# A change to a kernel

A Trainium2 kernel in Tile for eight cores. Each change is traced through the code before it is run; then its result is given, and at the end why.

## The inputs

From the reference program:

~~~python
kernel_name = 'mk_seq_postln_d1_jaxref_r8_2b4ec6'
~~~

The reference program's inputs, by name, type and shape, before any split over the cores:

~~~text
L0_attn_hidden_states: bfloat16 [8, 1024, 128]
L0_attn_q_w: bfloat16 [1024, 128]
L0_attn_k_w: bfloat16 [256, 128]
L0_attn_v_w: bfloat16 [256, 128]
L0_attn_o_w: bfloat16 [128, 1024]
L0_attn_dw_r: bfloat16 [128, 1, 7]
L0_attn_pw_r: bfloat16 [128, 128]
L0_attn_dw_i: bfloat16 [128, 1, 7]
L0_attn_pw_i: bfloat16 [128, 128]
L0_attn_gate_w: bfloat16 [128, 128]
L0_attn_alpha_raw: bfloat16 [1]
L0_ffn_centroid: bfloat16 [8, 128]
L0_ffn_Wg: bfloat16 [8, 128, 342]
L0_ffn_bg: bfloat16 [8, 342]
L0_ffn_W1: bfloat16 [8, 128, 342]
L0_ffn_b1: bfloat16 [8, 342]
L0_ffn_W2: bfloat16 [8, 342, 128]
L0_ffn_b2: bfloat16 [8, 128]
~~~

## The kernel

This version passes the check below.

~~~python
import numpy as np
import ml_dtypes
import concourse.bass as bass
import concourse.tile as tile
from concourse import mybir
F32 = mybir.dt.float32
BF = mybir.dt.bfloat16
FH = mybir.dt.float16
ACT = mybir.ActivationFunctionType
OP = mybir.AluOpType
AX = mybir.AxisListType
CORES = ("core_a", "core_b", "hbm")
EPS = 1e-5
NE, D, HF = 8, 128, 342
NR = 22
HP = 16 * NR
class _Sched:
    LAT = {"PE": 195, "Act": 165, "DVE": 145, "Pool": 140}
    def __init__(self):
        self.t, self.banks = {}, {}
    def add(self, name, eng, dur, deps, emit, prio, bank=None, ready=None):
        self.t[name] = dict(eng=(eng,), dur={eng: dur}, deps=deps, emit=emit, prio=prio, bank=bank, ready=ready, flex=False)
    def flex(self, name, dur, deps, emit, prio):
        self.t[name] = dict(eng=tuple(dur), dur=dur, deps=deps, emit=emit, prio=prio, bank=None, ready=None, flex=True)
    def either(self, name, deps, emit, prio, pair):
        self.flex(name, {"DVE": 335, "Pool": 1107}, deps, emit, prio)
        self.t[name]["pair"] = pair
    def gate(self, k, deps, emit_v, emit_a, emit_m):
        self.t[f"t{k}"] = dict(eng=("DVE", "Act"), dur={"DVE": 663, "Act": 571}, deps=deps, emit=None, prio=50 + k, bank=None, ready=None, flex=False,
                               gate=(k, emit_v, emit_a, emit_m))
    def run(self):
        free = {e: 0 for e in ("PE", "Act", "DVE", "Pool")}
        done, end, log = {}, {}, []
        held = {b: None for b in self.banks}
        todo = dict(self.t)
        now = 0
        while todo:
            started = True
            while started:
                started = False
                for e in ("PE", "Act", "DVE", "Pool"):
                    if free[e] > now:
                        continue
                    best = None
                    for name, t in todo.items():
                        if e not in t["eng"]:
                            continue
                        deps = t["deps"]
                        g = t.get("gate")
                        if g is not None and e == "Act":
                            if free["DVE"] < now + 100 or any(x in todo and all(done.get(d, 1e9) <= now for d in todo[x]["deps"]) for x in self.silus):
                                continue
                            deps = deps[:1]
                        if any(done.get(d, 1e9) > now for d in deps):
                            continue
                        if t["bank"] is not None and not any(self._free(b, held, end, now) for b in held):
                            continue
                        if best is None or t["prio"] < todo[best]["prio"]:
                            best = name
                    if best is None:
                        continue
                    t = todo[best]
                    if t["prio"] >= 45 and any(
                        e in x["eng"] and x["prio"] < 45 and max((done.get(d, 1e9) for d in x["deps"]), default=0) < now + 0.6 * t["dur"][e] for x in todo.values()
                    ):
                        continue
                    todo.pop(best)
                    dur = t["dur"][e]
                    if "pair" in t and e == "DVE":
                        k = int(best[1:])
                        p = f"w{k ^ 1}"
                        if p in todo and all(done.get(d, 1e9) <= now for d in todo[p]["deps"]):
                            todo.pop(p)
                            dur = 602
                            end[p] = now + dur
                            done[p] = now + dur + self.LAT[e]
                            t = dict(t, flex=False, emit=t["pair"])
                    free[e] = now + dur
                    end[best] = now + dur
                    done[best] = now + (t["ready"] or dur) + self.LAT[e]
                    emit = t["emit"]
                    g = t.get("gate")
                    if g is not None:
                        k, ev, ea, em = g
                        if e == "DVE":
                            emit = ev
                            done[f"h{k}"] = done[best]
                        else:
                            emit = ea
                            todo[f"h{k}"] = dict(eng=("DVE", "Pool") if not self.pool_busy(done, todo, now) else ("DVE",), dur={"DVE": 335, "Pool": 1107}, deps=[best, f"s{k}"], emit=em,
                                                 prio=50 + k, bank=None, ready=None, flex=True)
                    if t["flex"]:
                        emit = (lambda f, e_: lambda: f(e_))(emit, e)
                    if t["bank"] is not None:
                        b = next(b for b in held if self._free(b, held, end, now))
                        held[b] = t["bank"]
                        emit = (lambda f, b_: lambda: f(b_))(emit, b)
                    log.append((now, len(log), emit))
                    started = True
            nxt = [v for v in free.values() if v > now] + [v for v in done.values() if v > now] + [v + 150 for v in end.values() if v + 150 > now]
            now = min(nxt)
        for _, _, emit in sorted(log, key=lambda x: x[:2]):
            emit()
    def pool_busy(self, done, todo, now):
        return done.get("WB0", 1e9) <= now
    def _free(self, b, held, end, now):
        need = self.banks[b] if held[b] is None else [held[b]]
        return all(end.get(n, 1e9) + 150 <= now for n in need)
    @property
    def silus(self):
        return [n for n in self.t if n[0] == "s" and n[1:].isdigit()]
def input_shard_spec():
    return {"L0_attn_hidden_states": (CORES, None, None)}
def _tables():
    t = np.arange(64)
    ang = 2 * np.pi * np.outer(np.arange(33), t) / 64
    fr, fi = np.cos(ang), -np.sin(ang)
    low = np.zeros((128, 2, 2, 4))
    high = np.zeros((128, 2, 2, 29))
    for c in range(2):
        rows = slice(64 * c, 64 * c + 64)
        for ri, f in enumerate((fr, fi)):
            low[rows, ri, c, :] = f[:4].T
            high[rows, ri, c, :] = f[4:].T
    low = low.reshape(128, 16)
    low_hi = low.astype(np.float16)
    low_lo = (low - low_hi.astype(np.float64)).astype(np.float16)
    f16 = lambda v: v.astype(np.float16)
    b16 = lambda v: v.astype(ml_dtypes.bfloat16).view(np.float16)
    eye = np.eye(128)
    tab1 = np.concatenate([low_hi, low_lo, f16(high.reshape(128, 116)), b16(eye)], 1)
    wt = np.full(33, 2.0)
    wt[0] = wt[32] = 1.0
    mr = wt[:, None] * np.cos(ang) / 64
    mi = -wt[:, None] * np.sin(ang) / 64
    mi[0] = mi[32] = 0.0
    mhigh = np.zeros((2, 2, 32, 2, 64))
    mlow = np.zeros((2, 16, 4, 16, 64))
    for ri, m in enumerate((mr, mi)):
        for c in range(2):
            mhigh[ri, c, :29, c, :] = 0.5 * m[4:]
        for n in range(16):
            mlow[ri, n, :, n, :] = m[:4]
    tab3 = np.concatenate([mhigh.reshape(128, 128), mlow.reshape(128, 1024)], 1).astype(np.float16)
    n_of = (np.arange(64) // 4)
    left = np.zeros((128, 128))
    right = np.zeros((128, 64))
    for n in range(16):
        left[n] = np.tile(n_of == n, 2)
        right[n] = np.where(n_of > n, -1e30, 0.0)
    tab2 = np.concatenate([f16(eye), b16(left), b16(right)], 1)
    return tab1, tab2, tab3
def kernel(tc, ins, outs):
    nc = tc.nc
    a = {k[len("L0_attn_"):]: v for k, v in ins.items() if k.startswith("L0_attn_")}
    m = {k[len("L0_ffn_"):]: v for k, v in ins.items() if k.startswith("L0_ffn_")}
    out = outs[0]
    tab1_np, tab2_np, tab3_np = _tables()
    tab1_d = nc.inline_tensor(tab1_np, name="tab1_c")
    tab2_d = nc.inline_tensor(tab2_np, name="tab2_c")
    tab3_d = nc.inline_tensor(tab3_np, name="tab3_c")
    with (
        tc.tile_pool(name="c", bufs=1) as cp,
        tc.tile_pool(name="w", bufs=4) as wp,
        tc.tile_pool(name="dr", bufs=1, space=bass.MemoryType.DRAM) as dp,
        tc.tile_pool(name="ps", bufs=1, space=bass.MemoryType.PSUM) as pp,
    ):
        def ct(shape, dt, name):
            return cp.tile(shape, dt, name=name)
        def bank(b, shape, dt, name):
            return pp.tile(shape, dt, name=name, tag=f"b{b}")
        warm = ct([128, 512], BF, "warm")
        nc.vector.memset(warm[:], 0.0)
        wps_ = bank(7, [128, 512], F32, "warmp")
        for _ in range(9):
            nc.tensor.matmul(wps_[:], lhsT=warm[:, 0:128], rhs=warm[:], start=True, stop=True)
        x_sb = ct([128, 8, 128], BF, "x_sb")
        xv = a["hidden_states"].rearrange("o (j p) c -> p (o j) c", p=128)
        tab1 = ct([128, 276], FH, "tab1")
        tab2 = ct([128, 320], FH, "tab2")
        tab3 = ct([128, 1152], FH, "tab3")
        qw = ct([128, 8, 128], BF, "qw")
        kw = ct([128, 2, 128], BF, "kw")
        vw = ct([128, 2, 128], BF, "vw")
        ow = ct([128, 1024], BF, "ow")
        sm = ct([128, 3, 128], BF, "sm")
        dw = ct([128, 2, 7], BF, "dw")
        al = ct([128, 1], BF, "al")
        cen = ct([8, 128], BF, "cen")
        bias = ct([128, 2, NR], BF, "bias")
        wg = ct([128, NE, HP], BF, "wg")
        w1 = ct([128, NE, HP], BF, "w1")
        w2 = ct([128, NR, 128], BF, "w2")
        nc.sync.dma_start(out=x_sb[:, 0:4], in_=xv[:, 0:4])
        nc.scalar.dma_start(out=tab1[:], in_=tab1_d[:, :])
        nc.gpsimd.dma_start(out=dw[:, 0], in_=a["dw_r"].rearrange("c o k -> c (o k)"))
        nc.gpsimd.dma_start(out=dw[:, 1], in_=a["dw_i"].rearrange("c o k -> c (o k)"))
        nc.sync.dma_start(out=x_sb[:, 4:8], in_=xv[:, 4:8])
        nc.scalar.dma_start(out=qw[:], in_=a["q_w"].rearrange("(p i) c -> p i c", i=8))
        nc.sync.dma_start(out=kw[:], in_=a["k_w"].rearrange("(p i) c -> p i c", i=2))
        nc.scalar.dma_start(out=tab2[:], in_=tab2_d[:, :])
        nc.sync.dma_start(out=vw[:], in_=a["v_w"].rearrange("(p i) c -> p i c", i=2))
        nc.gpsimd.dma_start(out=sm[:, 2], in_=a["gate_w"][:, :])
        nc.sync.dma_start(out=sm[:, 0], in_=a["pw_r"][:, :])
        nc.sync.dma_start(out=sm[:, 1], in_=a["pw_i"][:, :])
        nc.sync.dma_start(out=ow[:], in_=a["o_w"][:, :])
        nc.sync.dma_start(out=tab3[:], in_=tab3_d[:, :])
        nc.sync.dma_start(out=al[:], in_=a["alpha_raw"][:].partition_broadcast(128))
        nc.sync.dma_start(out=cen[:], in_=m["centroid"][:, :])
        eyeb, eyeh = tab1[:, 148:276].bitcast(BF), tab2[:, 0:128]
        mleft, mright = tab2[0:16, 128:256].bitcast(BF), tab2[0:16, 256:320].bitcast(BF)
        mhigh = tab3[:, 0:128]
        braw = ct([8, 2, HP], BF, "braw")
        nc.vector.memset(braw[:], 0.0)
        nc.vector.memset(braw[:, 0, HF:HF + 1], 32.0)
        nc.vector.memset(braw[:, 1, HF:HF + 1], 1 / 32)
        for i, k in enumerate(("bg", "b1")):
            nc.sync.dma_start(out=braw[:, i, 0:HF], in_=m[k][:, :])
        nc.vector.memset(w2[:, 12:NR], 0.0)
        nc.vector.memset(wg[:, :, HF:HP], 0.0)
        nc.vector.memset(w1[:, :, HF:HP], 0.0)
        for e0 in (0, 4):
            nc.sync.dma_start(out=wg[:, e0:e0 + 4, 0:HF], in_=m["Wg"][e0:e0 + 4].rearrange("e d h -> d e h"))
            nc.sync.dma_start(out=w1[:, e0:e0 + 4, 0:HF], in_=m["W1"][e0:e0 + 4].rearrange("e d h -> d e h"))
        hb = 15 * NR
        bd = dp.tile([2, NE, HP], BF, name="bd")
        for e in range(NE):
            nc.sync.dma_start(out=w2[16 * e:16 * e + 15].rearrange("q r d -> q (r d)"), in_=m["W2"][e, 0:hb].rearrange("(q r) d -> q (r d)", r=NR))
        w2v = w2[:].rearrange("(e q) r d -> e q r d", q=16)
        nc.sync.dma_start(out=w2v[:, 15, 0:HF - hb], in_=m["W2"][:, hb:HF])
        nc.sync.dma_start(out=w2v[:, 15, HF - hb], in_=m["b2"][:, :])
        xp = ct([128, 2, 16, 35], FH, "xp")
        y = ct([128, 2, 16, 32], FH, "y")
        ones = ct([128, 128], BF, "ones")
        epst = ct([128, 1], F32, "epst")
        nc.gpsimd.memset(xp[:, :, :, 0:6], 0.0)
        nc.gpsimd.memset(y[:, :, :, 29:32], 0.0)
        nc.gpsimd.memset(ones[:], 1.0)
        nc.gpsimd.memset(epst[:], EPS)
        eye2 = ct([128, 128], BF, "eye2")
        eyef = ct([128, 128], F32, "eyef")
        eyen = ct([128, 128], BF, "eyen")
        diag = ct([128, 2, 7, 128], BF, "diag")
        dwf = ct([128, 2, 7], F32, "dwf")
        x16 = ct([128, 2, 8, 8], FH, "x16")
        mean = ct([128, 8, 2, 2, 32], FH, "mean")
        def make_diag(ri):
            nc.gpsimd.tensor_tensor(out=diag[:, ri], in0=eyeb.unsqueeze(1).to_broadcast([128, 7, 128]),
                                    in1=dwf[:, ri].unsqueeze(2).to_broadcast([128, 7, 128]), op=OP.mult)
        def mm(out, lhsT, rhs, start=False, stop=True):
            nc.tensor.matmul(out, lhsT=lhsT, rhs=rhs, start=start, stop=stop, skip_group_check=True)
        ENG = mybir.EngineType
        with tc.manual_schedule(engines={ENG.PE, ENG.Activation, ENG.DVE, ENG.Pool}):
            ind = ct([32, 4, 128], BF, "ind")
            nc.gpsimd.tensor_copy(out=ind[:].rearrange("p j (e q) -> p (j e) q", q=16), in_=eyeb[0:32, 0:32].unsqueeze(2).to_broadcast([32, 32, 16]))
            nc.gpsimd.tensor_copy(out=dwf[:], in_=dw[:])
            make_diag(0)
            nc.vector.tensor_copy(out=eyef[:], in_=eyeb)
            nc.vector.tensor_scalar(out=eye2[:], in0=eyeb, scalar1=2.0, scalar2=None, op0=OP.mult)
            nc.vector.tensor_scalar(out=eyen[:], in0=eyeb, scalar1=-1.0, scalar2=None, op0=OP.mult)
            lowp = bank(6, [128, 8, 2, 8], F32, "lowp")
            for j in range(8):
                mm(lowp[:, j], x_sb[:, j], tab1[:, 0:16], start=(j == 0), stop=False)
                mm(lowp[:, j], x_sb[:, j], tab1[:, 16:32])
            lowv = lowp[:].rearrange("p j r t -> p r j t")
            xlh = ct([128, 2, 8, 8], BF, "xlh")
            xll = ct([128, 2, 8, 8], BF, "xll")
            xlh2 = xlh[:].rearrange("p r j t -> p (r j t)")
            xll2 = xll[:].rearrange("p r j t -> p (r j t)")
            nc.vector.tensor_copy(out=xlh[:], in_=lowv)
            nc.vector.tensor_sub(out=xll[:], in0=lowv, in1=xlh[:])
            qwT = ct([128, 8, 128], BF, "qwT")
            kwT = ct([128, 256], BF, "kwT")
            qwv = qwT[:].rearrange("c a (b q i) -> c i (a b) q", b=2, i=8)
            pk = bank(2, [128, 2, 128], BF, "pt_k")
            pts_q = [bank(half, [128, 4, 128], BF, f"pt_q{half}") for half in range(2)]
            for i in range(4):
                nc.tensor.transpose(pts_q[0][:, i], qw[:, i], eyeb)
            for i in range(2):
                nc.tensor.transpose(pk[:, i], kw[:, i], eyeb)
            for i in range(4):
                nc.tensor.transpose(pts_q[1][:, i], qw[:, 4 + i], eyeb)
            nc.vector.tensor_copy(out=qwv[:, 0:4], in_=pts_q[0][:].rearrange("c i (h q) -> c i h q", q=8))
            nc.scalar.copy(out=kwT[:].rearrange("c (p i) -> c i p", i=2), in_=pk[:])
            nc.scalar.copy(out=qwv[:, 4:8], in_=pts_q[1][:].rearrange("c i (h q) -> c i h q", q=8))
            nc.scalar.copy(out=x16[:], in_=lowv)
            for d2 in range(2):
                nc.gpsimd.tensor_copy(out=mean[:, :, d2], in_=x16[:, 0].rearrange("p j (c k) -> p j c k", c=2)[:, :, :, 0:1].to_broadcast([128, 8, 2, 32]))
            make_diag(1)
            hp = [bank(3 + b, [128, 2, 4, 58], F32, f"hp{b}") for b in range(2)]
            for j in range(8):
                mm(hp[j // 4][:, :, j % 4], x_sb[:, j], tab1[:, 32:148].rearrange("p (r c) -> p r c", r=2), start=(j % 4 == 0))
            for b, eng_copy in enumerate((nc.scalar.copy, nc.vector.tensor_copy)):
                eng_copy(out=xp[:, :, 8 * b:8 * b + 8, 6:35], in_=hp[b][:].rearrange("p r j (c l) -> p r (j c) l", c=2))
            qT = ct([128, 8, 128], F32, "qT")
            kT = ct([128, 4, 128], F32, "kT")
            kp = bank(2, [128, 4, 128], F32, "kp")
            for v in range(4):
                for lohi, xx in enumerate((xlh2, xll2)):
                    for half in range(2):
                        mm(kp[64 * half:64 * half + 64, v], kwT[:, 64 * v:64 * v + 64], xx, start=(v == 0 and lohi == 0), stop=(lohi == 1))
            nc.scalar.copy(out=kT[:], in_=kp[:])
            def q_mm(b):
                qp = bank(1 - b, [128, 4, 128], F32, f"qp{b}")
                for i in range(4):
                    mm(qp[:, i], qwT[:, 4 * b + i], xlh2, start=(i == 0), stop=False)
                    mm(qp[:, i], qwT[:, 4 * b + i], xll2)
                (nc.scalar.copy if b else nc.vector.tensor_copy)(out=qT[:, 4 * b:4 * b + 4], in_=qp[:])
            q_mm(0)
            q_mm(1)
            vwT = ct([128, 256], BF, "vwT")
            smT = ct([128, 3, 128], BF, "smT")
            owT = ct([128, 8, 128], BF, "owT")
            pts = bank(6, [128, 8, 128], BF, "pt_s")
            for i in (2, 0, 1):
                nc.tensor.transpose(pts[:, i], sm[:, i], eyeb)
            for i in range(2):
                nc.tensor.transpose(pts[:, 3 + i], vw[:, i], eyeb)
            nc.vector.tensor_copy(out=smT[:], in_=pts[:, 0:3])
            nc.scalar.copy(out=vwT[:].rearrange("c (p i) -> c i p", i=2), in_=pts[:, 3:5])
            S = [bank((5, 7)[par], [128, 8, 64], F32, f"S{par}") for par in range(2)]
            for par in range(2):
                mm(S[par][:], mleft, mright.unsqueeze(1).to_broadcast([16, 8, 64]), start=True, stop=False)
            for p in range(8):
                for par in range(2):
                    r = slice(64 * par, 64 * par + 64)
                    for ri in range(2):
                        c = slice(64 * ri, 64 * ri + 64)
                        mm(S[par][c, p], qT[r, p, c], kT[r, p // 2, c])
            tg = ct([128, 8, 128], FH, "tg")
            alp = ct([128, 1], F32, "alp")
            v16 = ct([128, 2, 256], FH, "v16")
            nm = [wp.tile([128, 8], BF, name=f"nm{par}", bufs=1) for par in range(2)]
            P16 = [wp.tile([128, 8, 64], FH, name=f"P16{par}", bufs=1) for par in range(2)]
            PT = [ct([128, 4, 128], FH, f"PT{par}") for par in range(2)]
            oT = ct([128, 2, 4, 128], FH, "oT")
            ht = ct([128, 8, 128], FH, "ht")
            A16 = ct([128, 128], FH, "A16")
            cpz, hh, zs = {}, {}, {}
            def gate_mm(b):
                gp = bank((2, 0)[b], [128, 4, 128], F32, f"gp{b}")
                for i in range(4):
                    mm(gp[:, i], mean[:, 4 * b + i].rearrange("p d c l -> p (d c l)"), smT[:, 2], start=(i == 0))
                nc.scalar.activation(out=tg[:, 4 * b:4 * b + 4], in_=gp[:], func=ACT.Tanh, scale=0.5 / 64)
            def conv(b, k0, k1):
                if b not in cpz:
                    cpz[b] = bank((1, 4)[b], [128, 2, 8, 29], F32, f"cp{b}")
                for k in range(k0, k1):
                    ri, j = divmod(k, 7)
                    mm(cpz[b][:, ri], diag[:, ri, j], xp[:, ri, 8 * b:8 * b + 8, j:j + 29], start=(k == 0), stop=(j == 6))
            def gelu(b):
                nc.scalar.activation(out=y[:, :, 8 * b:8 * b + 8, 0:29], in_=cpz[b][:], func=ACT.Gelu)
            def sub_max(par):
                mm(S[par][:], eyeb, nm[par][:].unsqueeze(2).to_broadcast([128, 8, 64]))
                nc.scalar.activation(out=P16[par][:], in_=S[par][:], func=ACT.Exp, scale=0.125)
            def transpose_p(par):
                ptp = bank((4, 6)[par], [128, 4, 128], FH, f"ptp{par}")
                for i in range(4):
                    nc.tensor.transpose(ptp[:, i], P16[par][:, 2 * i:2 * i + 2].rearrange("p h k -> p (h k)"), eyeh)
                nc.vector.tensor_copy(out=PT[par][:], in_=ptp[:])
            def hh_mm(b):
                hh[b] = bank((1, 0)[b], [128, 4, 128], F32, f"hh{b}")
                for i in range(4):
                    j = 4 * b + i
                    for ri in range(2):
                        mm(hh[b][64 * ri:64 * ri + 64, i], y[:, ri, 2 * j:2 * j + 2].rearrange("p c l -> p (c l)"), smT[:, ri], start=(i == 0))
            def ht_mul(b):
                nc.vector.scalar_tensor_tensor(out=ht[:, 4 * b:4 * b + 4], in0=tg[:, 4 * b:4 * b + 4], scalar=1.0, in1=hh[b][:], op0=OP.add, op1=OP.mult)
            def z_pre(k):
                zs[k] = bank((3, 5, 4, 1)[k], [128, 2, 128], F32, f"z{k}")
                mm(zs[k][:], eye2[:], x_sb[:, 2 * k:2 * k + 2], start=True, stop=False)
            def z_high(k):
                mm(zs[k][:], mhigh, ht[:, 2 * k:2 * k + 2], stop=False)
            def z_low(k):
                for j in (2 * k, 2 * k + 1):
                    mm(zs[k][:, j % 2], tab3[:, 128 + 128 * j:256 + 128 * j], A16[:])
            for par in range(2):
                nc.vector.tensor_reduce(out=nm[par][:], in_=S[par][:], axis=AX.X, op=OP.max, negate=True)
            gate_mm(0)
            nc.scalar.activation(out=alp[:], in_=al[:], func=ACT.Tanh, scale=0.5)
            vp = bank(4, [128, 2, 256], F32, "vp")
            for ri in range(2):
                for half in range(2):
                    mm(vp[64 * half:64 * half + 64, ri], x16[:, ri].rearrange("p j t -> p (j t)"), vwT[:], start=(ri == 0))
            nc.vector.tensor_copy(out=v16[:], in_=vp[:])
            conv(0, 0, 2)
            sub_max(0)
            conv(0, 2, 4)
            sub_max(1)
            nc.scalar.preload_act_table(ACT.Gelu)
            nc.gpsimd.dma_start(out=bd[:].rearrange("i e h -> e i h"), in_=braw[:])
            nc.gpsimd.tensor_scalar(out=alp[:], in0=alp[:], scalar1=1.0, scalar2=0.5, op0=OP.add, op1=OP.mult)
            nc.gpsimd.dma_start(out=bias[:], in_=bd[:].rearrange("i e (q r) -> (e q) i r", r=NR))
            conv(0, 4, 6)
            transpose_p(0)
            conv(0, 6, 8)
            transpose_p(1)
            conv(0, 8, 14)
            gelu(0)
            cT = ct([128, 8], BF, "cT")
            csh = ct([128, 8], BF, "csh")
            csl = ct([128, 8], BF, "csl")
            csq = ct([128, 8], F32, "csq")
            biasf = ct([128, 2, NR], F32, "biasf")
            cps = bank(2, [128, 8], BF, "cps")
            nc.tensor.transpose(cps[:], cen[:], eyeb[0:8, 0:8])
            nc.vector.tensor_scalar(out=cT[:], in0=cps[:], scalar1=-2.0, scalar2=None, op0=OP.mult)
            nc.gpsimd.tensor_tensor(out=csq[:], in0=cT[:], in1=cT[:], op=OP.mult)
            nc.gpsimd.tensor_scalar(out=csq[:], in0=csq[:], scalar1=0.25, scalar2=None, op0=OP.mult)
            nc.gpsimd.tensor_copy(out=csh[:], in_=csq[:])
            nc.gpsimd.tensor_tensor(out=csl[:], in0=csq[:], in1=csh[:], op=OP.subtract)
            nc.gpsimd.tensor_copy(out=biasf[:], in_=bias[:])
            gate_mm(1)
            opb = [bank((5, 7)[a_], [128, 4, 128], F32, f"op{a_}") for a_ in range(2)]
            smb = [bank((2, 0)[a_], [128, 4, 128], F32, f"sm{a_}") for a_ in range(2)]
            smr = ct([128, 2, 4, 128], FH, "smr")
            oU = ct([128, 2, 4, 128], FH, "oU")
            for a_ in range(2):
                for par in range(2):
                    mm(smb[a_][64 * par:64 * par + 64], ones[64 * a_:64 * a_ + 64, 0:64], PT[par][64 * a_:64 * a_ + 64], start=True)
            for a_ in range(2):
                with nc.allow_low_precision(reason="as fine as the fp16 weights"):
                    nc.vector.reciprocal(out=smr[:, a_], in_=smb[a_][:])
            for v in range(4):
                for ri in range(2):
                    for a_ in range(2):
                        for par in range(2):
                            mm(opb[a_][64 * par:64 * par + 64, v, 64 * ri:64 * ri + 64], v16[64 * a_:64 * a_ + 64, ri, 64 * v:64 * v + 64],
                               PT[par][64 * a_:64 * a_ + 64, v, 64 * ri:64 * ri + 64], start=(v == 0 and ri == 0))
            for a_ in range(2):
                nc.scalar.copy(out=oU[:, a_], in_=opb[a_][:])
            pto = bank(3, [128, 8, 128], BF, "pt_o")
            for i in range(8):
                nc.tensor.transpose(pto[:, i], ow[:, 128 * i:128 * i + 128], eyeb)
            for half in range(2):
                nc.scalar.copy(out=owT[:, 4 * half:4 * half + 4], in_=pto[:, 4 * half:4 * half + 4])
            nc.scalar.preload_act_table(ACT.Sqrt)
            hh_mm(0)
            Ap = bank(6, [128, 128], F32, "Ap")
            mm(Ap[:], xlh2, eyen[:], start=True, stop=False)
            mm(Ap[:], xll2, eyen[:], stop=False)
            for a_ in range(2):
                nc.vector.tensor_tensor(out=oT[:, a_], in0=oU[:, a_], in1=smr[:, a_], op=OP.mult)
                for v in range(4):
                    mm(Ap[:], oT[:, a_, v], owT[:, 2 * v + a_], stop=(a_ == 1 and v == 3))
                if a_ == 0:
                    for k in range(2):
                        z_pre(k)
            ht_mul(0)
            nc.vector.tensor_scalar(out=A16[:], in0=Ap[:], scalar1=alp[:], scalar2=None, op0=OP.mult)
            for k in range(2):
                z_high(k)
            for k in range(2):
                z_low(k)
            conv(1, 0, 14)
            P_, A_, V_, G_ = "PE", "Act", "DVE", "Pool"
            sched = _Sched()
            B1 = 56
            T = sched.add
            dps = bank(2, [128, 512], F32, "dps")
            x32 = ct([128, 8, 128], F32, "x32")
            xT = ct([128, 1024], BF, "xT")
            xlT = ct([128, 1024], BF, "xlT")
            xn = wp.tile([128, 8], F32, name="xn", bufs=1)
            st = ct([128, 8, 6], F32, "st")
            mv = ct([128, 8, 2], F32, "mv")
            rs = ct([128, 8], F32, "rs")
            nb = ct([128, 8], F32, "nb")
            xtps = {}
            def seed(yr, q):
                yi = yr.bitcast(mybir.dt.int32)
                nc.vector.tensor_single_scalar(out=yi, in_=q.bitcast(mybir.dt.int32), scalar=1, op=OP.logical_shift_right)
                nc.vector.tensor_scalar(out=yi, in0=yi, scalar1=-1.0, scalar2=float(0x5F3759DF), op0=OP.mult, op1=OP.add)
            def steps_g(yr, q, t1):
                gp = nc.gpsimd
                for _ in range(2):
                    gp.tensor_tensor(out=t1, in0=yr, in1=yr, op=OP.mult)
                    gp.tensor_tensor(out=t1, in0=t1, in1=q, op=OP.mult)
                    gp.tensor_scalar(out=t1, in0=t1, scalar1=-0.5, scalar2=1.5, op0=OP.mult, op1=OP.add)
                    gp.tensor_tensor(out=yr, in0=yr, in1=t1, op=OP.mult)
            def step_v(yr, q, t1):
                nc.vector.tensor_tensor(out=t1, in0=yr, in1=yr, op=OP.mult)
                nc.vector.scalar_tensor_tensor(out=t1, in0=t1, scalar=-0.5, in1=q, op0=OP.mult, op1=OP.mult)
                nc.vector.scalar_tensor_tensor(out=yr, in0=t1, scalar=1.5, in1=yr, op0=OP.add, op1=OP.mult)
            def newton(pref, yr, q, t1, dep, prio):
                T(pref + "i", V_, 280, [dep], lambda: seed(yr, q), prio)
                T(pref + "k", G_, 2000, [pref + "i"], lambda: steps_g(yr, q, t1), prio)
                return pref + "k"
            def x_norm_v(j):
                nc.vector.tensor_scalar(out=x32[:, j], in0=zs[j // 2][:, j % 2], scalar1=mv[:, j, 0:1], scalar2=rs[:, j:j + 1], op0=OP.subtract, op1=OP.mult)
            def x_norm_a(j):
                nc.scalar.activation(out=x32[:, j], in_=zs[j // 2][:, j % 2], func=ACT.Identity, scale=rs[:, j:j + 1], bias=nb[:, j:j + 1])
            def x_tr(j):
                if j % 4 == 0:
                    xtps[j // 4] = bank((7, 0)[j // 4], [128, 512], F32, f"xtp{j // 4}")
                nc.tensor.transpose(xtps[j // 4][:, 128 * (j % 4):128 * (j % 4) + 128], x32[:, j], eyef[:])
            ve1 = ct([128, 4], F32, "ve1")
            tn1 = ct([128, 4], F32, "tn1")
            def seed1():
                nc.vector.tensor_scalar(out=ve1[:], in0=mv[:, 4:8, 1], scalar1=EPS, scalar2=None, op0=OP.add)
                seed(rs[:, 4:8], ve1[:])
            T("lg", A_, 1283, ["sq0"], lambda: nc.scalar.preload_act_table(ACT.Gelu), 20)
            T("ge", A_, 438, ["lg"], lambda: gelu(1), 20)
            T("ls", A_, 1283, ["ge"], lambda: nc.scalar.preload_act_table(ACT.Silu), 20)
            T("hh", P_, 350, ["ge"], lambda: hh_mm(1), 20)
            T("ht", V_, 602, ["hh"], lambda: ht_mul(1), B1)
            for k in (2, 3):
                T(f"z{k}", P_, 400, ["ht"], lambda k=k: [f(k) for f in (z_pre, z_high, z_low)], 20)
            for j in range(8):
                p = 0 if j < 4 else B1
                T(f"bn{j}", V_, 198, [f"z{j // 2}"] if j > 3 else [], lambda j=j: nc.vector.bn_stats(out=st[:, j], in_=zs[j // 2][:, j % 2]), p)
                T(f"ag{j}", V_, 77, [f"bn{j}"], lambda j=j: nc.vector.bn_aggr(out=mv[:, j], in_=st[:, j]), p + 1)
            T("sq0", A_, 193, [f"ag{j}" for j in range(4)], lambda: nc.scalar.activation(out=rs[:, 0:4], in_=mv[:, 0:4, 1], func=ACT.Sqrt, bias=epst[:]), 0)
            T("rc0", V_, 94, ["sq0"], lambda: nc.vector.reciprocal(out=rs[:, 0:4], in_=rs[:, 0:4]), 1)
            T("sd1", V_, 480, [f"ag{j}" for j in range(4, 8)], seed1, B1 + 1)
            T("rc1", G_, 2000, ["sd1"], lambda: steps_g(rs[:, 4:8], ve1[:], tn1[:]), B1)
            for b in range(2):
                jj = slice(4 * b, 4 * b + 4)
                d = f"rc{b}"
                if b:
                    T("nb1", G_, 160, [d], lambda jj=jj: nc.gpsimd.tensor_tensor(out=nb[:, jj], in0=mv[:, jj, 0], in1=rs[:, jj], op=OP.mult), B1)
                    T("nc1", G_, 160, ["nb1"], lambda jj=jj: nc.gpsimd.tensor_scalar(out=nb[:, jj], in0=nb[:, jj], scalar1=-1.0, scalar2=None, op0=OP.mult), B1)
                p = B1 if b else 4
                T(f"xa{b}", G_, 160, [d], lambda jj=jj: nc.gpsimd.tensor_tensor(out=xn[:, jj], in0=rs[:, jj], in1=rs[:, jj], op=OP.mult), p)
                T(f"xb{b}", G_, 160, [f"xa{b}"], lambda jj=jj: nc.gpsimd.tensor_tensor(out=xn[:, jj], in0=xn[:, jj], in1=mv[:, jj, 1], op=OP.mult), p)
                T(f"xn{b}", G_, 160, [f"xb{b}"], lambda jj=jj: nc.gpsimd.tensor_scalar(out=xn[:, jj], in0=xn[:, jj], scalar1=128.0, scalar2=None, op0=OP.mult), p)
                for i in range(4):
                    j = 4 * b + i
                    if b == 0:
                        T(f"no{j}", V_, 319, [d], lambda j=j: x_norm_v(j), 3)
                    else:
                        sched.flex(f"no{j}", {V_: 319, A_: 344}, ["nc1"], lambda e, j=j: (x_norm_a if e == A_ else x_norm_v)(j), B1)
                    T(f"tr{j}", P_, 131, [f"no{j}"], lambda j=j: x_tr(j), 3)
                T(f"xT{b}", A_, 478, [f"tr{j}" for j in range(4 * b, 4 * b + 4)], lambda b=b: nc.scalar.copy(out=xT[:, 512 * b:512 * b + 512], in_=xtps[b][:]), B1 if b else 3)
            T("xl0", V_, 602, ["xT0"], lambda: nc.vector.tensor_tensor(out=xlT[:, 0:512], in0=xtps[0][:], in1=xT[:, 0:512], op=OP.subtract), 4)
            T("xl1", V_, 602, ["xT1"], lambda: nc.vector.tensor_tensor(out=xlT[:, 512:1024], in0=xtps[1][:], in1=xT[:, 512:1024], op=OP.subtract), 60)
            WB = ct([128, 1024], BF, "WB")
            def route(b, prio):
                def rt(shape, name, dt=F32):
                    return wp.tile([128, 4] + shape, dt, name=f"{name}{b}", bufs=1)
                d2t, top, q2, g1, g2 = rt([8], "d2t"), rt([8], "top"), rt([2], "q2"), rt([8], "g1"), rt([8], "g2")
                qr, t1, df, we = rt([2], "qr"), rt([2], "t1"), rt([], "df"), rt([8], "we", BF)
                wts = ct([32, 128], BF, f"wts{b}")
                jj = slice(4 * b, 4 * b + 4)
                n = lambda s_: f"{s_}{b}"
                tiles = {}
                def dist_mm():
                    dp_ = dps if b == 0 else bank(2, [128, 512], F32, "dps1")
                    dpv = tiles["d"] = dp_[:, 0:32].rearrange("p (j e) -> p j e", j=4)
                    mm(dpv, ones[:], csh[:].unsqueeze(1).to_broadcast([128, 4, 8]), start=True, stop=False)
                    mm(dpv, ones[:], csl[:].unsqueeze(1).to_broadcast([128, 4, 8]), stop=False)
                    for i in range(4):
                        j = 4 * b + i
                        mm(dpv[:, i], xT[:, 128 * j:128 * j + 128], cT[:], stop=False)
                        mm(dpv[:, i], xlT[:, 128 * j:128 * j + 128], cT[:])
                def select():
                    nc.vector.tensor_tensor(out=d2t[:], in0=tiles["d"], in1=xn[:, jj].unsqueeze(2).to_broadcast([128, 4, 8]), op=OP.add)
                    for j in range(4):
                        nc.vector.max(out=top[:, j], in_=d2t[:, j])
                    nc.vector.tensor_scalar(out=q2[:], in0=top[:, :, 0:2], scalar1=1e-12, scalar2=None, op0=OP.max)
                mask = [
                    lambda: nc.vector.tensor_tensor(out=g2[:], in0=d2t[:], in1=top[:, :, 1:2].to_broadcast([128, 4, 8]), op=OP.is_ge),
                    lambda: nc.vector.tensor_tensor(out=g1[:], in0=d2t[:], in1=top[:, :, 0:1].to_broadcast([128, 4, 8]), op=OP.is_ge),
                    lambda: nc.vector.tensor_scalar(out=g2[:], in0=g2[:], scalar1=0.5, scalar2=None, op0=OP.mult),
                    lambda: nc.vector.tensor_tensor(out=g1[:], in0=g1[:], in1=g2[:], op=OP.subtract),
                ]
                def masks():
                    for f in mask:
                        f()
                def root_v():
                    mask[0]()
                    seed(qr[:], q2[:])
                    mask[1]()
                    step_v(qr[:], q2[:], t1[:])
                    mask[2]()
                    step_v(qr[:], q2[:], t1[:])
                    mask[3]()
                    nc.vector.tensor_tensor(out=q2[:], in0=q2[:], in1=qr[:], op=OP.mult)
                    nc.vector.tensor_tensor(out=df[:], in0=q2[:, :, 0], in1=q2[:, :, 1], op=OP.subtract)
                def weigh():
                    nc.vector.tensor_tensor(out=g1[:], in0=g1[:], in1=df[:].unsqueeze(2).to_broadcast([128, 4, 8]), op=OP.mult)
                    nc.vector.tensor_tensor(out=we[:], in0=g1[:], in1=g2[:], op=OP.add)
                def turn():
                    tiles["w"] = bank(2, [32, 128], BF, n("wtp"))
                    nc.tensor.transpose(tiles["w"][:], we[:].rearrange("p j e -> p (j e)"), eyeb)
                def spread():
                    tiles["s"] = bank(2, [128, 4, 128], F32, n("wps"))
                    for i in range(4):
                        mm(tiles["s"][:, i], ind[:, i], wts[:], start=(i == 0))
                T(n("di"), P_, 300, [n("xl")] + (["WB0"] if b else []), dist_mm, prio)
                T(n("se"), V_, 750, [n("di"), n("xn")], select, prio)
                if b == 0:
                    T(n("df"), V_, 2050, [n("se")], root_v, prio - 1)
                    ready = [n("th")]
                else:
                    d = newton(n("r"), qr[:], q2[:], t1[:], n("se"), prio)
                    T(n("ma"), V_, 480, [n("se")], masks, prio + 1)
                    T(n("mq"), G_, 160, [d], lambda: nc.gpsimd.tensor_tensor(out=q2[:], in0=q2[:], in1=qr[:], op=OP.mult), prio)
                    T(n("df"), G_, 160, [n("mq")], lambda: nc.gpsimd.tensor_tensor(out=df[:], in0=q2[:, :, 0], in1=q2[:, :, 1], op=OP.subtract), prio)
                    ready = [n("th"), n("ma")]
                T(n("th"), A_, 97, [n("df")], lambda: nc.scalar.activation(out=df[:], in_=df[:], func=ACT.Tanh, scale=0.5), prio)
                T(n("we"), V_, 310, ready, weigh, prio)
                T(n("wt"), P_, 175, [n("we")], turn, prio)
                T(n("ws"), V_, 131, [n("wt")], lambda: nc.vector.tensor_copy(out=wts[:], in_=tiles["w"][:]), prio)
                T(n("wp"), P_, 373, [n("ws")], spread, prio)
                T(n("WB"), A_, 478, [n("wp")], lambda: nc.scalar.copy(out=WB[:, 512 * b:512 * b + 512], in_=tiles["s"][:].rearrange("p i t -> p (i t)")), prio)
            route(0, 5)
            route(1, 60)
            wgf = wg[:].rearrange("p e (q r) -> p r (e q)", r=NR)
            w1f = w1[:].rearrange("p e (q r) -> p r (e q)", r=NR)
            NU = 2 * NR
            tok = [slice(512 * hf, 512 * hf + 512) for hf in range(2)]
            gt, ut, st_, hs, ubs, os_ = {}, {}, {}, {}, {}, {}
            def four(o, src, rhs, start=False, stop=False):
                v = src.rearrange("k (p i) -> k p i", i=4)
                for i in range(4):
                    mm(o[:, i], v[:, :, i], rhs, start=(start and i == 0), stop=stop)
            def o_begin(hf):
                os_[hf] = bank((6, 2)[hf], [128, 4, 128], F32, f"o{hf}")
                four(os_[hf], xT[:, tok[hf]], eyeb, start=True)
            def up(k, which, b):
                hf, r = divmod(k, NR)
                t = bank(b, [128, 512], F32, "gu"[which])
                if which == 0 and 0 < k < 8:
                    mm(t[:, 0:256], wgf[:, r], xT[:, 0:256], start=True)
                mm(t[:], (wgf, w1f)[which][:, r], xT[:, tok[hf]], start=True)
                (gt, ut)[which][k] = t
            def silu(k):
                st_[k] = wp.tile([128, 512], BF, name="s", bufs=10)
                nc.scalar.activation(out=st_[k][:], in_=gt[k][:], func=ACT.Silu, bias=biasf[:, 0, k % NR:k % NR + 1])
            pairs = {}
            def h_tile(k):
                if k // 2 not in pairs:
                    pairs[k // 2] = wp.tile([128, 2, 512], BF, name="h", bufs=17)
                return pairs[k // 2][:, k % 2]
            def gate_v(k):
                hs[k] = h_tile(k)
                nc.vector.scalar_tensor_tensor(out=hs[k], in0=ut[k][:], scalar=biasf[:, 1, k % NR:k % NR + 1], in1=st_[k][:], op0=OP.add, op1=OP.mult)
            def gate_a(k):
                ubs[k] = wp.tile([128, 512], BF, name="ub", bufs=10)
                nc.scalar.activation(out=ubs[k][:], in_=ut[k][:], func=ACT.Identity, bias=biasf[:, 1, k % NR:k % NR + 1])
            def gate_m(k, eng):
                hs[k] = h_tile(k)
                eng.tensor_tensor(out=hs[k], in0=ubs[k][:], in1=st_[k][:], op=OP.mult)
            def weight(k, eng):
                eng.tensor_tensor(out=hs[k], in0=hs[k], in1=WB[:, tok[k // NR]], op=OP.mult)
            def weight2(k):
                h2 = pairs[k // 2]
                nc.vector.tensor_tensor(out=h2[:], in0=h2[:], in1=WB[:, tok[k // NR]].unsqueeze(1).to_broadcast([128, 2, 512]), op=OP.mult)
            T("ob0", P_, 264, ["xT0"], lambda: o_begin(0), 55)
            T("ob1", P_, 264, ["xT1", "WB1"], lambda: o_begin(1), 900)
            eng_of = {V_: nc.vector, G_: nc.gpsimd}
            sched.banks = {3: ["no0", "no1"], 5: ["no2", "no3"], 7: ["xl0"], 4: ["no4", "no5"], 1: ["no6", "no7"], 0: ["xl1"]}
            for k in range(NU):
                hf, r = divmod(k, NR)
                T(f"g{k}", P_, 263 + (131 if 0 < k < 8 else 0), [f"xT{hf}"], lambda b, k=k: up(k, 0, b), 50 + k, bank=f"s{k}")
                T(f"u{k}", P_, 263, [f"g{k}"], lambda b, k=k: up(k, 1, b), 50 + k, bank=f"t{k}")
                T(f"s{k}", A_, 571, [f"g{k}", "ls"], lambda k=k: silu(k), 50 + k)
                sched.gate(k, [f"u{k}", f"s{k}"], lambda k=k: gate_v(k), lambda k=k: gate_a(k), lambda e, k=k: gate_m(k, eng_of[e]))
                sched.either(f"w{k}", [f"h{k}", f"WB{hf}"], lambda e, k=k: weight(k, eng_of[e]), (74 + k / 100 if hf == 0 else 300 + k), pair=lambda k=k: weight2(k))
                T(f"d{k}", P_, 264, [f"w{k}", f"ob{hf}"], lambda k=k, hf=hf, r=r: four(os_[hf], hs[k], w2[:, r]), 80 + k / 100 if hf == 0 else 400 + k)
            yo0 = ct([128, 4, 128], BF, "yo0")
            st2 = ct([128, 8, 6], F32, "st2")
            mv2 = ct([128, 8, 2], F32, "mv2")
            ve2 = ct([128, 4], F32, "ve2")
            rs2 = ct([128, 8], F32, "rs2")
            t12 = ct([128, 4], F32, "t12")
            def y_norm(yo, i, j):
                nc.vector.tensor_scalar(out=yo[:, i], in0=os_[j // 4][:, j % 4], scalar1=mv2[:, j, 0:1], scalar2=rs2[:, j:j + 1], op0=OP.subtract, op1=OP.mult)
            nb2 = ct([128, 4], F32, "nb2")
            def y_norm_a(yo, i, j):
                nc.scalar.activation(out=yo[:, i], in_=os_[j // 4][:, j % 4], func=ACT.Identity, scale=rs2[:, j:j + 1], bias=nb2[:, j:j + 1])
            done0 = [f"d{k}" for k in range(NR)]
            def stats2():
                for j in range(4):
                    nc.vector.bn_stats(out=st2[:, j], in_=os_[0][:, j])
                for j in range(4):
                    nc.vector.bn_aggr(out=mv2[:, j], in_=st2[:, j])
            def seed2():
                nc.vector.tensor_scalar(out=ve2[:], in0=mv2[:, 0:4, 1], scalar1=EPS, scalar2=None, op0=OP.add)
                seed(rs2[:, 0:4], ve2[:])
            def root2():
                steps_g(rs2[:, 0:4], ve2[:], t12[:])
                nc.gpsimd.tensor_tensor(out=nb2[:], in0=mv2[:, 0:4, 0], in1=rs2[:, 0:4], op=OP.mult)
                nc.gpsimd.tensor_scalar(out=nb2[:], in0=nb2[:], scalar1=-1.0, scalar2=None, op0=OP.mult)
            T("cn", V_, 1150, done0, stats2, 49)
            T("cs", V_, 480, ["cn"], seed2, 49)
            T("nd2", G_, 2550, ["cs"], root2, 49)
            T("yo0", A_, 4 * 344, ["nd2"], lambda: [y_norm_a(yo0, j, j) for j in range(4)], 49)
            def send(i, yo):
                inc = cc.remote_dma_broadcast_einops(evs[i][:], yo[:].rearrange("p i c -> p (i c)"), remote_sem=cc.sems[i], repeat="R p f -> S p R f")
                cc.wait_inc(cc.sems[i], inc, acquire=[evs[i][:]])
            def store(i, hf, i0, i1):
                nc.sync.dma_start(out=out[:, tok[hf], :].rearrange("r (p i) c -> p r i c", i=4)[:, :, i0:i1], in_=evs[i][:].rearrange("p r (i c) -> p r i c", c=128))
            def send0():
                send(0, yo0)
                store(0, 0, 0, 4)
            T("sh0", G_, 200, ["yo0"], send0, 49)
            evs = [ct([128, 8, 128 * n], BF, f"ev{i}") for i, n in enumerate((4, 2, 2))]
            with tc.collective(replica_groups=[list(range(8))], shared_outs=[e[:] for e in evs], sems=3) as cc:
                sched.run()
                def stats(js):
                    for j in js:
                        nc.vector.bn_stats(out=st2[:, j], in_=os_[1][:, j - 4])
                def root(js):
                    for j in js:
                        nc.vector.bn_aggr(out=mv2[:, j], in_=st2[:, j])
                    jj = slice(js[0], js[-1] + 1)
                    nc.scalar.activation(out=rs2[:, jj], in_=mv2[:, jj, 1], func=ACT.Sqrt, bias=epst[:])
                def finish(js, i):
                    jj = slice(js[0], js[-1] + 1)
                    nc.vector.reciprocal(out=rs2[:, jj], in_=rs2[:, jj])
                    yo = ct([128, 2, 128], BF, f"yo1{i}")
                    for n, j in enumerate(js):
                        y_norm(yo, n, j)
                    send(i, yo)
                    store(i, 1, js[0] - 4, js[-1] - 3)
                stats((4, 5))
                root((4, 5))
                stats((6, 7))
                finish((4, 5), 1)
                root((6, 7))
                finish((6, 7), 2)
~~~

## The check

Each version is built for the chip and then run in the instruction-level simulator with its race detector on. The run must end, and the outputs must be finite and agree with the reference within bounds. A version can fail by a data race, a semaphore race, a deadlock, NaN or inf, wrong values, a read of memory that it has not written, or a refusal by the build. The simulator fills memory that was never written with NaN and refuses most reads of bytes that still belong to an earlier tile. Tile gives a tile its slot at its first write; tiles of one tag take their slots in the order in which the code first writes them, while other ready work may be reordered; a deadlock over slots is found when the kernel is built.

## Change 1, to the kernel above

~~~diff
--- before.py
+++ after.py
@@ -331,7 +331,10 @@
             alp = ct([128, 1], F32, "alp")
             v16 = ct([128, 2, 256], FH, "v16")
             nm = [wp.tile([128, 8], BF, name=f"nm{par}", bufs=1) for par in range(2)]
-            P16 = [wp.tile([128, 8, 64], FH, name=f"P16{par}", bufs=1) for par in range(2)]
+            P = [wp.tile([128, 64, 8], FH, name=f"P{par}", bufs=1) for par in range(2)]
+            P16 = [wp.tile([128, 64, 8], FH, name=f"P16{par}", bufs=1) for par in range(2)]
+            sme = wp.tile([128, 2, 8], F32, name="sme", bufs=1)
+            smr = wp.tile([128, 2, 8], FH, name="smr", bufs=1)
             PT = [ct([128, 4, 128], FH, f"PT{par}") for par in range(2)]
             oT = ct([128, 2, 4, 128], FH, "oT")
             ht = ct([128, 8, 128], FH, "ht")
@@ -352,11 +355,11 @@
                 nc.scalar.activation(out=y[:, :, 8 * b:8 * b + 8, 0:29], in_=cpz[b][:], func=ACT.Gelu)
             def sub_max(par):
                 mm(S[par][:], eyeb, nm[par][:].unsqueeze(2).to_broadcast([128, 8, 64]))
-                nc.scalar.activation(out=P16[par][:], in_=S[par][:], func=ACT.Exp, scale=0.125)
+                nc.scalar.activation(out=P[par][:].rearrange("p k h -> p h k"), in_=S[par][:], func=ACT.Exp, scale=0.125)
             def transpose_p(par):
                 ptp = bank((4, 6)[par], [128, 4, 128], FH, f"ptp{par}")
                 for i in range(4):
-                    nc.tensor.transpose(ptp[:, i], P16[par][:, 2 * i:2 * i + 2].rearrange("p h k -> p (h k)"), eyeh)
+                    nc.tensor.transpose(ptp[:, i], P16[par][:, :, 2 * i:2 * i + 2].rearrange("p k h -> p h k"), eyeh)
                 nc.vector.tensor_copy(out=PT[par][:], in_=ptp[:])
             def hh_mm(b):
                 hh[b] = bank((1, 0)[b], [128, 4, 128], F32, f"hh{b}")
@@ -391,6 +394,13 @@
             nc.gpsimd.dma_start(out=bd[:].rearrange("i e h -> e i h"), in_=braw[:])
             nc.gpsimd.tensor_scalar(out=alp[:], in0=alp[:], scalar1=1.0, scalar2=0.5, op0=OP.add, op1=OP.mult)
             nc.gpsimd.dma_start(out=bias[:], in_=bd[:].rearrange("i e (q r) -> (e q) i r", r=NR))
+            for par in range(2):
+                nc.vector.reduce_sum(out=sme[:, par], in_=P[par][:].rearrange("p k h -> p h k"), axis=AX.X)
+            with nc.allow_low_precision(reason="as fine as the fp16 weights"):
+                for par in range(2):
+                    nc.vector.reciprocal(out=smr[:, par], in_=sme[:, par])
+            for par in range(2):
+                nc.vector.tensor_tensor(out=P16[par][:], in0=P[par][:], in1=smr[:, par].unsqueeze(1).to_broadcast([128, 64, 8]), op=OP.mult)
             conv(0, 4, 6)
             transpose_p(0)
             conv(0, 6, 8)
@@ -412,23 +422,12 @@
             nc.gpsimd.tensor_copy(out=biasf[:], in_=bias[:])
             gate_mm(1)
             opb = [bank((5, 7)[a_], [128, 4, 128], F32, f"op{a_}") for a_ in range(2)]
-            smb = [bank((2, 0)[a_], [128, 4, 128], F32, f"sm{a_}") for a_ in range(2)]
-            smr = ct([128, 2, 4, 128], FH, "smr")
-            oU = ct([128, 2, 4, 128], FH, "oU")
-            for a_ in range(2):
-                for par in range(2):
-                    mm(smb[a_][64 * par:64 * par + 64], ones[64 * a_:64 * a_ + 64, 0:64], PT[par][64 * a_:64 * a_ + 64], start=True)
-            for a_ in range(2):
-                with nc.allow_low_precision(reason="as fine as the fp16 weights"):
-                    nc.vector.reciprocal(out=smr[:, a_], in_=smb[a_][:])
             for v in range(4):
                 for ri in range(2):
                     for a_ in range(2):
                         for par in range(2):
                             mm(opb[a_][64 * par:64 * par + 64, v, 64 * ri:64 * ri + 64], v16[64 * a_:64 * a_ + 64, ri, 64 * v:64 * v + 64],
                                PT[par][64 * a_:64 * a_ + 64, v, 64 * ri:64 * ri + 64], start=(v == 0 and ri == 0))
-            for a_ in range(2):
-                nc.scalar.copy(out=oU[:, a_], in_=opb[a_][:])
             pto = bank(3, [128, 8, 128], BF, "pt_o")
             for i in range(8):
                 nc.tensor.transpose(pto[:, i], ow[:, 128 * i:128 * i + 128], eyeb)
@@ -440,7 +439,7 @@
             mm(Ap[:], xlh2, eyen[:], start=True, stop=False)
             mm(Ap[:], xll2, eyen[:], stop=False)
             for a_ in range(2):
-                nc.vector.tensor_tensor(out=oT[:, a_], in0=oU[:, a_], in1=smr[:, a_], op=OP.mult)
+                (nc.vector.tensor_copy if a_ else nc.scalar.copy)(out=oT[:, a_], in_=opb[a_][:])
                 for v in range(4):
                     mm(Ap[:], oT[:, a_, v], owT[:, 2 * v + a_], stop=(a_ == 1 and v == 3))
                 if a_ == 0:
~~~

### Trace

1. The diff, hunk by hunk.
 - Tiles: `P16` changes from [128, 8, 64] to [128, 64, 8] FH. New in `wp` with `bufs=1`: `P` (names P0, P1, same shape), `sme` [128, 2, 8] F32, `smr` [128, 2, 8] FH.
 - `sub_max`: Exp now writes `P[par]` through the view "p k h -> p h k".
 - `transpose_p`: the input becomes `P16[par][:, :, 2 * i:2 * i + 2]` viewed as p h k.
 - New DVE block before `conv(0, 4, 6)`: two `reduce_sum`, two `reciprocal`, two `tensor_tensor`.
 - Removed: PSUM tiles `smb` (banks 2 and 0), old `smr` and `oU` in `cp`, eight half-size ones matmuls' worth of code (four calls), two reciprocals, two Act copies.
 - `oT[:, a_]` is now a copy of `opb[a_]`: Act for a_=0, DVE for a_=1.

2. Layout of Exp. `S[par]` is [128, 8, 64]: partition 64*ri + query, then head index p, then key. The output view of `P` is [128, 8, 64] with steps 1 (h) and 8 (k). For h=0, k=0 the offset is 0; h=3, k=10 gives 83; h=7, k=63 gives 511, the last of 512 elements. All 512 offsets are distinct and written once. The destination is SBUF FH, so the narrow-PSUM-write rule does not apply.

3. Does the sum run over the right axis? `reduce_sum(out=sme[:, par], in_=P[par][:].rearrange("p k h -> p h k"), axis=AX.X)` reduces the innermost dimension, k, leaving [128, 8], which matches `sme[:, par]`. It is a free-axis reduction, which VectorE can do. The output is F32, so no low-precision sum is formed. The earlier `tensor_reduce` of `S` has the same form with max. Agrees.

4. Range of the reciprocal. After subtraction of the bf16-rounded row maximum, the largest entry is exp of 0.125 times that rounding error, so each sum likely lies within a small factor of the range 1 to 64. The mask `np.where(n_of > n, -1e30, 0.0)` leaves the diagonal block open in every row, so no row is wholly masked and no sum is zero. `smr` in fp16 holds 1/64 to about 1, and a small factor beyond, at about 5e-4 relative. The F32 to FH reciprocal is inside `allow_low_precision`, as the removed one was.

5. Broadcast of the scale. `smr[:, par].unsqueeze(1).to_broadcast([128, 64, 8])` has step 0 over k and step 1 over h. Element (k, h) of `P` meets 1/sum of head h, the proper softmax divisor for that partition's query. Both inputs and the output are FH in SBUF starting at partition 0, so the quadrant hang condition of two SBUF inputs is not met (the Trainium skill, VectorE page). Closed.

6. Does the transpose still give the same `PT`? For i=0 the view is heads 0 and 1, shape [128, 2, 64], element (h, k) at 8k + h. The old operand was [128, 128] at 64h + k. Flattened order is h major, k minor in both, so output partition is 64h + k as before. For i=3 the offsets are 8k + 6 and 8k + 7, last 511. The output `ptp[:, i]` is 128 unit-step FH columns, so every transpose pair is an aligned word.

7. Is a two-free-dimension input legal there? The steps cannot merge (1 for h, 8 for k), so the operand goes to TensorE as dims [partition], [1, 2], [8, 64]. The SBUF page of the Trainium skill describes an operand as a start address with a 4-D step/count layout, dim 0 carrying partitions; three dims fit. FWL's column-step condition concerns speed, not result. What remains is a shape check in `transpose` that insists on two dimensions; no printed line shows one, and the passing `mm` calls do take several free dimensions as rhs. Small residual doubt on the build.

8. Order on the engines. Act: tanh for gate 0, `alp`, Exp 0, Exp 1, preload Gelu. DVE: two maxima, `v16`, then the new six instructions, then `PT[0]`, `PT[1]`. PE: `sub_max(1)`, conv 4–6, then `transpose_p(0)`, which needs `P16[0]`. The new DVE work needs only Exp 0 and Exp 1, whose PE inputs precede both. Nothing in that chain waits on `transpose_p`, so there is no cycle. Every dependency passes through pool tiles, whose waits Tile generates, including the same-engine read of `sme` and `smr` just after their writes. The manual schedule fixes order; nothing printed switches that tracking off.

9. Is every new byte written before it is read? `P[0]` and `P[1]` are fully written by Exp; `sme` by both sums; `smr` by both reciprocals; `P16` fully by the multiply. No later line reads the removed four-dimensional `smr` or `oU`: their only reader was the old `oT` multiply, now replaced. `smb` was read only by the removed reciprocals. The name `P` does not shadow `P_`, which is bound separately.

10. Tags. The `wp` names of the changed tile lines are P0, P1, P160, P161, sme, smr, each distinct. The old `smr` in `cp` is gone, and the distinct names in `wp` share no slot. Space: removed 2 KiB + 2 KiB per partition, added 2 x 1 KiB plus small tiles, a shrinkage.

11. Banks 2 and 0 after the removal. Bank 2 goes `gp0`, `cps`, then `dps`; `cps` is read by `cT` on DVE. Bank 0 goes `qp1`, `gp1`, then `hh1` in the scheduled part; `gp1` is read by the Tanh on Act. Each predecessor has a reader issued before the successor's first write. No wait is lost, since each wait belongs to its own tile's release.

12. Banks 5 and 7. Previously both `opb` tiles were copied early; now `opb[0]` (bank 5) is read by `nc.scalar.copy` at a_=0, and `z_pre(1)` opens bank 5 later in that same iteration. The first write of `z1` waits for that copy, which waits only for earlier `opb` matmuls and earlier Act work. The `Ap` matmuls in front need the same copy anyway. `opb[1]` (bank 7) is read by DVE at a_=1; the next bank-7 user is `xtp0` inside `sched.run()`, much later. So the delayed reads make no cycle and no overwrite.

13. The two readers of `opb` are in different banks, PE writes of `Ap` are in bank 6 and `z0` in bank 3, and the write of `z1` in bank 5 waits for the copy of `opb[0]`, so the new copies meet no PSUM collision. Copy is in every activation set, so the preloaded Sqrt table does no harm. DVE's PSUM read has a single tensor input and writes FH to SBUF.

14. Is the value equal? The old path gave (v^T P^T) x 1/sum per query column; the new path gives v^T (P/sum)^T. The query's sum is constant along the key contraction, so these agree algebraically. The new rounding is fp16 on normalized weights, of the order already present in `oU` and `smr`. `oT` keeps its layout, so the `Ap` accumulation is unchanged.

15. Weighing: no race, cycle, stale byte or wrong index was found. The riskiest access is the strided, two-dimensional transpose input; `P16[par][:, :, 2 * i:2 * i + 2].rearrange("p k h -> p h k")` keeps 128 elements in the old order, within the operand encoding. A builder refusal there is the main residual risk. The forecast is a pass.

Verdict before the run: it passes the check (chance of passing: 88 in 100).

### Result

The version was refused by the build.

~~~text
AssertionError: matmul: the stationary operand (lhsT) lowers to [[512, 128], [1, 2], [8, 64]], which must be a [K, M] pattern with exactly one free dimension (got 3 dims including the partition dim); slice or rearrange lhsT so its free dims merge (the compiler back end: "RHS AP can only have one free dimension")
~~~

## Trying a fix

Step 7 saw this operand and took it for legal: `transpose` passes `P16` as lhsT. [512, 128] is the partitions, [1, 2] the two heads, [8, 64] the keys, which cannot merge. A repair needs unit-step head-major weights, which the multiply can write.

~~~diff
--- before.py
+++ after.py
@@ -333,5 +333,5 @@
             nm = [wp.tile([128, 8], BF, name=f"nm{par}", bufs=1) for par in range(2)]
             P = [wp.tile([128, 64, 8], FH, name=f"P{par}", bufs=1) for par in range(2)]
-            P16 = [wp.tile([128, 64, 8], FH, name=f"P16{par}", bufs=1) for par in range(2)]
+            P16 = [wp.tile([128, 8, 64], FH, name=f"P16{par}", bufs=1) for par in range(2)]
             sme = wp.tile([128, 2, 8], F32, name="sme", bufs=1)
             smr = wp.tile([128, 2, 8], FH, name="smr", bufs=1)
@@ -360,5 +360,5 @@
                 ptp = bank((4, 6)[par], [128, 4, 128], FH, f"ptp{par}")
                 for i in range(4):
-                    nc.tensor.transpose(ptp[:, i], P16[par][:, :, 2 * i:2 * i + 2].rearrange("p k h -> p h k"), eyeh)
+                    nc.tensor.transpose(ptp[:, i], P16[par][:, 2 * i:2 * i + 2].rearrange("p h k -> p (h k)"), eyeh)
                 nc.vector.tensor_copy(out=PT[par][:], in_=ptp[:])
             def hh_mm(b):
@@ -401,5 +401,5 @@
                     nc.vector.reciprocal(out=smr[:, par], in_=sme[:, par])
             for par in range(2):
-                nc.vector.tensor_tensor(out=P16[par][:], in0=P[par][:], in1=smr[:, par].unsqueeze(1).to_broadcast([128, 64, 8]), op=OP.mult)
+                nc.vector.tensor_tensor(out=P16[par][:].rearrange("p h k -> p k h"), in0=P[par][:], in1=smr[:, par].unsqueeze(1).to_broadcast([128, 64, 8]), op=OP.mult)
             conv(0, 4, 6)
             transpose_p(0)
~~~

Each transpose now reads 128 adjacent elements, one free dimension, exactly as before the change. The multiply writes (k, h) at offset 64h + k, so all 512 elements are filled once and `PT` keeps its order. The space is unchanged. The new strided VectorE output is in SBUF, where several free dimensions are allowed. The residual risk is a fault behind the refusal, such as in the sums or the later `opb` reads, though none shows in the code. Chance of passing: 92 in 100.

The patched version passed the check.

The run confirms that the build takes the merged operand and that the check passes; it was not run on a chip. The patch cures the fault for the check and adds no ordering. It gives up the key-major layout of `P16`, so the multiply writes keys-outer at a head step of 64. The try's "needs unit-step head-major weights" is too strong: the message asks for one free dimension and sets no step.

## Why change 1 failed

The data tile of a TensorE transpose is the stationary operand of a matmul, and the build allows that operand one free dimension. Two merge only where the outer step equals inner step times inner count. Before the change, `rearrange("p h k -> p (h k)")` on [128, 8, 64] met this: head step 64 equals 1 × 64.

On a chip. The build refuses this version, so no program exists and nothing reaches a chip.

The trace in hindsight. Step 7 went wrong. It computed the right pattern and noted that "The steps cannot merge", but closed on the general 4-D operand encoding and on "the passing `mm` calls do take several free dimensions as rhs". That is the moving operand. The TensorE page of the Trainium skill describes a transpose as a matmul of the form `out = in.T @ identity`; set beside `lhsT.T @ rhs`, the data is lhsT. The passing code flattens its stationary operands, such as `mean[...]` with "p d c l -> p (d c l)" and the old transpose input with "p (h k)". The new one could not be so grouped, which was the visible sign.

Step 6 is right about the order of the elements, and the patched version keeps that order. Step 15 repeated the fault by resting on "within the operand encoding", though it did name a builder refusal there as the main risk. Step 1's "eight half-size ones matmuls' worth of code (four calls)" is muddled: the loops issue four matmuls. Step 10's count holds: the removed `smr` and `oU` are 2 KiB each per partition, against 2 KiB for the two `P` tiles plus 96 bytes for `sme` and the new `smr`.

To carry over. When a change alters the layout of a tile passed to a matmul as lhsT or to a TensorE transpose as its data, with no perf mode such as DoubleRow set, write its free steps and counts and check that they merge into one dimension (outer step = inner step × inner count); freedom allowed to rhs proves nothing for lhsT.
